# A change to a kernel

A Trainium2 kernel in Tile. Each change is traced through the code before it is run; then its result is given, and at the end why.

## The kernel

This version passes the check below.

~~~python
import math
from contextlib import ExitStack
import concourse.bass as bass
import concourse.tile as tile
from concourse import mybir
from concourse._compat import with_exitstack
from concourse.masks import make_identity
F32 = mybir.dt.float32
F16 = mybir.dt.float16
U32 = mybir.dt.uint32
AF = mybir.ActivationFunctionType
ALU = mybir.AluOpType
AX = mybir.AxisListType
PSUM = bass.MemoryType.PSUM
DRAM = bass.MemoryType.DRAM
D = 512
KC = 4
NH = 16
HD = 32
L = 112
IMG = 257
NT = 118
CAP = 14
WS = 64.0
FS = 32.0
ISQ = 1.0 / math.sqrt(128.0)
PASSES = ((0, 0), (0, 1), (1, 0))
SOON = 144
HALVES = ("msFssFsFmFsmsmFwFwF", "sFFssmwFsFsFsFmFFFwmmFF")
FORD = "KcKQQKOOtoKVVKqVKbVaVV"
T_RU = 3
T_RB = 2
T_FW = 12
T_PE = 3
T_PT = 3
T_PB = 3
T_COS = "VGV"
T_A = "Q01W2"
T_LQ = 3
T_LS = 1
T_LV = -1
T_H3 = 9
class Stream:
    def __init__(self, todo=()):
        self.todo = list(todo)
    def step(self):
        while self.todo:
            try:
                next(self.todo[0])
                return
            except StopIteration:
                self.todo.pop(0)
    def drain(self):
        while self.todo:
            self.step()
def once(f, *args):
    f(*args)
    yield
def also(f, *args):
    f(*args)
    return
    yield
def part(gen):
    if gen:
        next(gen, None)
    yield
@with_exitstack
def whole(ctx, tc, a, NB, out):
    nc = tc.nc
    V, S, G, T = nc.vector, nc.scalar, nc.gpsimd, nc.tensor
    NG = NB // 8
    R = 8 * CAP
    TT = R * NG
    def pool(stack, name, bufs, side=None, space=None):
        kw = {"side": side} if side else {}
        if space:
            kw["space"] = space
        return stack.enter_context(tc.tile_pool(name=name, bufs=bufs, **kw))
    p_k = pool(ctx, "pk", 2, space=PSUM)
    p_o = pool(ctx, "po", 1, space=PSUM)
    dr = pool(ctx, "dr", 1, space=DRAM)
    base = pool(ctx, "base", 1)
    sm = pool(ctx, "sm", 4)
    cL = pool(ctx, "cL", 1)
    wL = pool(ctx, "wL", 2)
    one = ExitStack()
    p_m = pool(one, "pm", 1, space=PSUM)
    p_s = pool(one, "ps", 2, space=PSUM)
    p_a = pool(one, "pa", 1, space=PSUM)
    cp = pool(one, "cl", 1)
    wk = pool(one, "wl", 2)
    two = ExitStack()
    cr = pool(two, "cr", 1, side="right")
    wr_ = pool(two, "wr", 2, side="right")
    mhalf = base.tile([128, 1], F32, name="mhalf")
    G.memset(mhalf, -0.5)
    scores = [base.tile([L, 8], F32, name=f"scores{t}") for t in range(NG)]
    x1d = [dr.tile([L * 8, D], F32, name=f"x1d{t}") for t in range(NG)]
    def raw_tile(p):
        return p.tile([128, D], F32, name="craw", bufs=3)
    def split(dst, src, scale):
        S.activation(dst[0], src, AF.Copy, scale=scale)
        V.scalar_tensor_tensor(dst[1], src, scale, dst[0], ALU.mult, ALU.subtract)
    def load_weight(p, name):
        w2 = p.tile([128, 2, KC, D], F16, name=f"w_{name}")
        for kc in range(KC):
            raw = raw_tile(wr_)
            nc.sync.dma_start(raw, a[name][:, kc])
            split((w2[:, 0, kc], w2[:, 1, kc]), raw, WS)
        return w2
    def bcast(p, name, P, n=D):
        t = p.tile([P, n], F32, name=f"bc_{name}")
        nc.sync.dma_start(t, a[name].broadcast_to([P, n]))
        return t
    def matmul3_steps(ps, hi, lo, w2):
        for kc in range(KC):
            if kc == 2:
                yield
            T.matmul(ps, lhsT=hi[:, kc], rhs=w2[:, 0, kc], start=(kc == 0), stop=False)
            T.matmul(ps, lhsT=hi[:, kc], rhs=w2[:, 1, kc], start=False, stop=False)
            T.matmul(ps, lhsT=lo[:, kc], rhs=w2[:, 0, kc], start=False, stop=(kc == KC - 1))
    def matmul3(*args):
        for _ in matmul3_steps(*args):
            pass
    def kbank():
        return p_k.tile([128, D], F32, name="pk")
    def obank():
        return p_o.tile([128, D], F32, name="po")
    def soon():
        return tc.high_priority(offset=SOON)
    ksI = [cr.tile([128, NH, 128], F16, name=f"ksI{i}") for i in range(2)]
    ksT = cr.tile([128, NH, 128], F16, name="ksT")
    for t in ksI + [ksT]:
        G.memset(t[:, :, 96:128], 0.0)
    for t in ksI:
        G.memset(t[:, :, 96:97], 1.0)
    G.memset(ksT[:, :, 97:98], 1.0)
    kTs = [(cr if i == 2 else cp).tile([128, NH, 384], F16, name=f"kT{i}") for i in range(3)]
    qsP = [cp.tile([L, NH, 128], F16, name=f"qs{i}") for i in range(2)]
    vI = [cp.tile([128, 2, NH, 33], F16, name=f"vI{i}") for i in range(4)]
    vT = [cp.tile([128, 2, NH, 2, 33], F16, name=f"vT{i}") for i in range(2)]
    PW = 4 * L + 16
    pP = [cp.tile([128, 3, 2, PW], F16, name=f"P{i}") for i in range(2)]
    def fill_constants():
        for t in qsP:
            G.memset(t[:, :, 96:128], 0.0)
        for t in vI:
            G.memset(t[:, 0, :, 32:33], 1.0)
            G.memset(t[:, 1, :, 32:33], 0.0)
        for t in vT:
            G.memset(t, 0.0)
            G.memset(t[:, 0, :, 1, 32:33], 1.0)
        for t in pP:
            G.memset(t[:, :, :, 4 * L :], 0.0)
    KCOLS = (0, 32, 64)
    QCOLS = (0, 64, 32)
    def rms_stack(ps, n, bias, w, dst, cols):
        ch, cl, cd = (dst[:n, :, c : c + HD] for c in cols)
        t = wr_.tile([128, NH, HD], F32, name="nrm", bufs=2)[:n]
        tf = t.rearrange("p a b -> p (a b)")
        with soon():
            V.tensor_tensor(tf, ps[:n], bias[:n], ALU.add)
        ss = sm.tile([128, 1], F32, name="ss")
        S.activation(cd, t, AF.Square, accum_out=ss[:n])
        r = sm.tile([128, 1], F32, name="rinv")[:n]
        G.tensor_scalar(r, ss[:n], 1.0 / D, 1e-6 * WS * WS, ALU.mult, ALU.add)
        G.tensor_tensor(r, r, mhalf[:n], ALU.pow)
        if w is None:
            S.activation(ch, t, AF.Copy, scale=r)
            V.scalar_tensor_tensor(cl, t, r, ch, ALU.mult, ALU.subtract)
        else:
            V.scalar_tensor_tensor(tf, tf, r, w[:n], ALU.mult, ALU.mult)
            S.copy(ch, t)
            G.tensor_tensor(cl, t, ch, ALU.subtract)
        V.tensor_copy(cd, ch)
    state = {b: {} for b in range(NB)}
    def load_chunk(b, c):
        craw = raw_tile(wr_)
        nc.sync.dma_start(craw, a["ctxt"][b, c].rearrange("p k n -> p (k n)"))
        chl = wr_.tile([128, 2, KC, 128], F16, name="chl", bufs=4)
        S.copy(chl[:, 0].rearrange("p k n -> p (k n)"), craw)
        V.tensor_tensor(chl[:, 1].rearrange("p k n -> p (k n)"), craw, chl[:, 0].rearrange("p k n -> p (k n)"), ALU.subtract)
        state[b][f"c{c}"] = chl
    def keys(b):
        kT = kTs[b % 3]
        for c in (1, 2, 0):
            chl = state[b][f"c{c}"]
            pk = kbank()
            yield from matmul3_steps(pk, chl[:, 0], chl[:, 1], wki if c else wkt)
            if c == 0:
                ks = ksT
                rms_stack(pk, NT, bkt, nkt, ks, KCOLS)
                nc.sync.dma_start(ks[NT:128].rearrange("p a b -> p (a b)"), lkd[b : b + 1].broadcast_to([10, NH * 128]))
            else:
                ks = ksI[c - 1]
                rms_stack(pk, 128, bki, nki, ks, KCOLS)
            nc.sync.dma_start_transpose(kT[:, :, 128 * c : 128 * c + 128], ks.rearrange("p a b -> p (a b)"))
            yield
    def batch_values(b):
        return [vT[b % 2], vI[2 * (b % 2)], vI[2 * (b % 2) + 1]]
    def values(b):
        for c in (1, 2, 0):
            vt = batch_values(b)[c]
            chl = state[b].pop(f"c{c}")
            pv = kbank()
            yield from matmul3_steps(pv, chl[:, 0], chl[:, 1], wvi if c else wvt)
            if c == 0:
                n, vh, vl = NT, vt[:NT, 0, :, 1, 0:32], vt[:NT, 1, :, 1, 0:32]
                nc.sync.dma_start(vt[NT : NT + 1].rearrange("p u a i b -> p (u a i b)"), lvd[b : b + 1])
            else:
                n, vh, vl = 128, vt[:, 0, :, 0:32], vt[:, 1, :, 0:32]
            pvv = pv[:n].rearrange("p (a b) -> p a b", a=NH)
            with soon():
                S.copy(vh, pvv)
                V.tensor_tensor(vl, pvv, vh, ALU.subtract)
            yield
    def rowpow(x, scale, eps):
        r = sm.tile([L, 1], F32, name="lnr")
        G.tensor_scalar(r, x, scale, eps, ALU.mult, ALU.add)
        G.tensor_tensor(r, r, mhalf[:L], ALU.pow)
        return r
    def layer_norm_stats(t):
        st = sm.tile([L, 6], F32, name="st")
        V.bn_stats(st, t)
        mv = sm.tile([L, 2], F32, name="mv")
        V.bn_aggr(mv, st)
        return mv[:, 0:1], rowpow(mv[:, 1:2], 1.0, 1e-5)
    def split_transpose(p, t, name, bufs):
        hl = wL.tile([L, 2, D], F16, name="hl", bufs=2)
        S.copy(hl[:, 0], t)
        G.tensor_tensor(hl[:, 1], t, hl[:, 0], ALU.subtract)
        tT = p.tile([128, 2, KC, L], F16, name=name, bufs=bufs)
        nc.sync.dma_start_transpose(tT.rearrange("p u k l -> p (u k) l"), hl.rearrange("p u d -> p (u d)"))
        return tT
    def load_queries(b):
        xt = wr_.tile([L, D], F32, name="xt", bufs=2)
        nc.sync.dma_start(xt, a["x"][b])
        m, r = layer_norm_stats(xt)
        V.tensor_scalar(xt, xt, m, r, ALU.subtract, ALU.mult)
        state[b]["xT"] = split_transpose(wr_, xt, "xT", 1)
    def queries(b):
        xT = state[b]["xT"]
        pq = kbank()
        yield from matmul3_steps(pq[:L], xT[:, 0], xT[:, 1], wq)
        qs = qsP[b % 2]
        rms_stack(pq, L, bq, None, qs, QCOLS)
        q1 = state[b]["q1"] = wk.tile([128, NH, L], F16, name="q1", bufs=2)
        nc.sync.dma_start_transpose(q1, qs.rearrange("p a b -> p (a b)"))
        yield
    def maxima(b, g):
        qs, q1, kT = qsP[b % 2], state[b]["q1"], kTs[b % 3]
        for h in range(4 * g, 4 * g + 4, 2):
            pm = p_m.tile([L, 2, 512], F32, name="pm")
            for j in range(2):
                T.matmul(pm[:, j, :384], lhsT=q1[0:96, h + j, :], rhs=kT[0:96, h + j, :], start=True, stop=True)
            V.tensor_reduce(qs[:, h : h + 2, 96:97], pm[:, :, NT:384], AX.X, ALU.max, negate=True)
            V.tensor_reduce(qs[:, h : h + 2, 97:98], pm[:, :, 0:NT], AX.X, ALU.max, negate=True)
            if h % 4 == 2:
                q2 = state[b][f"q2{g}"] = wk.tile([128, 4, L], F16, name="q2", bufs=3)
                nc.sync.dma_start_transpose(q2, qs[:, 4 * g : 4 * g + 4].rearrange("p a b -> p (a b)"))
            yield
    def score(b, g):
        kT, q2 = kTs[b % 3], state[b][f"q2{g}"]
        P = pP[(4 * b + g) % 2]
        for c in range(3):
            ps = p_s.tile([128, 512], F32, name="ps")
            for j in range(4):
                T.matmul(ps[:, L * j : L * j + L], lhsT=kT[:, 4 * g + j, 128 * c : 128 * c + 128], rhs=q2[:, j, :], start=True, stop=True)
            p32 = wk.tile([128, 4 * L], F32, name="p32", bufs=2)
            S.activation(p32, ps[:, : 4 * L], AF.Exp)
            S.activation(P[:, c, 0, : 4 * L], ps[:, : 4 * L], AF.Exp)
            e = G if (g + c) % 2 else V
            e.tensor_tensor(P[:, c, 1, : 4 * L], p32, P[:, c, 0, : 4 * L], ALU.subtract)
            yield
    def weigh(b, g):
        vs = batch_values(b)
        P = pP[(4 * b + g) % 2]
        if g == 0:
            state[b]["ao"] = wL.tile([L, NH, HD], F32, name="ao", bufs=2)
        ao = state[b]["ao"]
        pa = p_a.tile([128, 4, 2, 33], F32, name="pa")
        for j in range(4):
            h = 4 * g + j
            o = L * j
            for c in range(3):
                K = 128 if c else NT + 1
                to = pa[:, j, 0] if c else pa[:, j]
                for n, (u, w) in enumerate(PASSES):
                    T.matmul(to, lhsT=P[:K, c, w, o : o + 128], rhs=vs[c][:K, u, h], start=(j == c == n == 0), stop=(j == 3 and c == n == 2))
        rc = sm.tile([L, 4, 2, 1], F32, name="rc")
        V.reciprocal(rc, pa[:L, :, :, 32:33])
        an = wL.tile([L, 4, 2, HD], F32, name="an", bufs=1)
        V.tensor_tensor(an, pa[:L, :, :, 0:32], rc.broadcast_to([L, 4, 2, HD]), ALU.mult)
        G.tensor_tensor(ao[:, 4 * g : 4 * g + 4], an[:, :, 0], an[:, :, 1], ALU.add)
    def finish(b):
        aT = split_transpose(wL, state[b]["ao"].rearrange("p a b -> p (a b)"), "aT", 1)
        xr = wL.tile([L, D], F32, name="xr", bufs=1)
        nc.sync.dma_start(xr, a["x"][b])
        G.tensor_tensor(xr, xr, crow, ALU.add)
        yield
        po = obank()
        yield from matmul3_steps(po[:L], aT[:, 0], aT[:, 1], wo)
        x1 = xr
        V.scalar_tensor_tensor(x1, po[:L], 1.0 / (WS * WS), xr, ALU.mult, ALU.add)
        nc.sync.dma_start(x1d[b // 8][L * (b % 8) : L * (b % 8) + L], x1)
        m, r = layer_norm_stats(x1)
        hs = wL.tile([L, D], F32, name="hs", bufs=1)
        sc = sm.tile([L, 1], F32, name="sc")
        V.scalar_tensor_tensor(hs, x1, m, wr, ALU.subtract, ALU.mult, accum_out=sc)
        G.tensor_tensor(scores[b // 8][:, b % 8 : b % 8 + 1], sc, r, ALU.mult)
        ab = sm.tile([L, 2], F32, name="ab")
        V.scalar_tensor_tensor(ab[:, 1:2], m, -1.0, r, ALU.mult, ALU.mult)
        V.tensor_scalar(ab[:, 0:1], r, 1.0, 1.0, ALU.mult, ALU.add)
        S.activation(hs, x1, AF.Identity, scale=ab[:, 0:1], bias=ab[:, 1:2])
        nc.sync.dma_start(out[L * b : L * b + L], hs)
        yield
    def ok(b):
        return 0 <= b < NB
    nq = raw_tile(wr_)
    nc.sync.dma_start(nq, a["nq"].broadcast_to([128, D]))
    def key_constants(bias, norm):
        b, n = bcast(cr, bias, 128), bcast(cr, norm, 128)
        G.tensor_scalar(b, b, WS, 0.0, ALU.mult, ALU.add)
        V.scalar_tensor_tensor(n, n, 1.0 / math.sqrt(HD), nq, ALU.mult, ALU.mult)
        return b, n
    lkd = dr.tile([NB, NH * 128], F16, name="lkd")
    lvd = dr.tile([NB, 2 * NH * 66], F16, name="lvd")
    for c in (1, 2):
        load_chunk(0, c)
    wki = load_weight(cr, "kiw")
    bki, nki = key_constants("kib", "nki")
    lraw = raw_tile(wr_).rearrange("p (k n) -> p k n", k=KC)[:, :, :NB]
    nc.sync.dma_start(lraw, a["ctxl"])
    lhl = wr_.tile([128, 2, KC, 128], F16, name="chl", bufs=4)[:, :, :, :NB]
    S.copy(lhl[:, 0], lraw)
    V.tensor_tensor(lhl[:, 1], lraw, lhl[:, 0], ALU.subtract)
    load_chunk(0, 0)
    pl = kbank()
    matmul3(pl[:NB], lhl[:, 0], lhl[:, 1], wki)
    rms_stack(pl, NB, bki, nki, ksI[0], KCOLS)
    nc.sync.dma_start(lkd, ksI[0][:NB].rearrange("p a b -> p (a b)"))
    wkt = load_weight(cr, "kw")
    bkt, nkt = key_constants("kb", "nk")
    for _ in keys(0):
        pass
    load_queries(0)
    wq = load_weight(cr, "qw")
    bq = bcast(cr, "qb", L)
    G.tensor_scalar(bq, bq, WS, 0.0, ALU.mult, ALU.add)
    wvi = load_weight(cr, "viw")
    pl = kbank()
    matmul3(pl[:NB], lhl[:, 0], lhl[:, 1], wvi)
    lvs = vT[1][:NB]
    G.memset(lvs, 0.0)
    G.memset(lvs[:, 0, :, 0, 32:33], 1.0)
    plv = pl[:NB].rearrange("p (a b) -> p a b", a=NH)
    S.copy(lvs[:, 0, :, 0, 0:32], plv)
    V.tensor_tensor(lvs[:, 1, :, 0, 0:32], plv, lvs[:, 0, :, 0, 0:32], ALU.subtract)
    nc.sync.dma_start(lvd, lvs.rearrange("p u a i b -> p (u a i b)"))
    fill_constants()
    for _ in queries(0):
        pass
    wvt = load_weight(cr, "vw")
    for _ in values(0):
        pass
    if NB > 1:
        load_queries(1)
        load_chunk(1, 1)
        load_chunk(1, 2)
    wo = load_weight(cL, "ow")
    wr = bcast(base, "wr", 128)
    bvc = sm.tile([128, 2, KC], F32, name="bvc", bufs=1)
    nc.sync.dma_start(bvc, a["bvcol"])
    bvs = sm.tile([128, KC], F32, name="bvs", bufs=1)
    V.tensor_tensor(bvs, bvc[:, 0], bvc[:, 1], ALU.add)
    V.tensor_scalar_mul(bvs, bvs, WS)
    bvh = sm.tile([128, 2, KC], F16, name="bvh", bufs=1)
    V.tensor_copy(bvh[:, 0], bvs)
    V.tensor_tensor(bvh[:, 1], bvs, bvh[:, 0], ALU.subtract)
    crow = bcast(cL, "ob", L)
    bvx = wL.tile([128, 2, KC, L], F16, name="aT", bufs=1)
    V.tensor_copy(bvx, bvh.unsqueeze(3).broadcast_to([128, 2, KC, L]))
    pc = kbank()
    matmul3(pc[:L], bvx[:, 0], bvx[:, 1], wo)
    V.scalar_tensor_tensor(crow, pc[:L], 1.0 / (WS * WS), crow, ALU.mult, ALU.add)
    wr = wr[:L]
    FH, FKV, I = 16, 8, 2048
    E = {}
    rows, sel, gate, seld = {}, {}, {}, {}
    kF, vF, PT = {}, {}, {}
    ident = base.tile([128, 128], F32, name="ident")
    make_identity(nc, ident)
    boff = base.tile([8, 1], F32, name="boff")
    nc.sync.dma_start(boff, a["f_boff"])
    hT = base.tile([128, 2, KC, TT], F16, name="hT")
    def rms_split_T(x, hl, dst, t):
        ss = sm.tile([R, 1], F32, name="fss")
        S.activation(hl[:, 0], x, AF.Square, accum_out=ss)
        r = rowpow(ss, 1.0 / D, 1e-6)
        S.activation(hl[:, 0], x, AF.Copy, scale=r)
        V.scalar_tensor_tensor(hl[:, 1], x, r, hl[:, 0], ALU.mult, ALU.subtract)
        nc.sync.dma_start_transpose(dst.rearrange("p u k l -> p (u k) l")[:, :, R * t : R * t + R], hl.rearrange("p u d -> p (u d)"))
    def gather_x1(dst, t):
        G.indirect_dma_start(out=dst, out_offset=None, in_=x1d[t], in_offset=bass.IndirectOffsetOnAxis(ap=rows[t][:, 1:2], axis=0))
    def pick(t):
        pt = obank()
        T.transpose(pt[:8, :L], scores[t], ident[:L, :L])
        sc = base.tile([8, L], F32, name="sct")
        V.tensor_copy(sc, pt[:8, :L])
        idx = base.tile([8, 16], U32, name="idx")
        m8 = base.tile([8, 16], F32, name="m8")
        V.max(m8[:, 0:8], sc)
        V.max_index(idx[:, 0:8], m8[:, 0:8], sc)
        V.match_replace(sc, m8[:, 0:8], sc, -3.0e38)
        V.max(m8[:, 8:16], sc)
        V.max_index(idx[:, 8:16], m8[:, 8:16], sc)
        neg = base.tile([8, 16], F32, name="neg")
        V.memset(neg, -1.0e6)
        V.tensor_scalar(neg[:, :CAP], idx[:, :CAP], -1.0, 0.0, ALU.mult, ALU.add)
        srt = base.tile([8, 16], F32, name="srt")
        V.max(srt[:, 0:8], neg)
        V.match_replace(neg, srt[:, 0:8], neg, -2.0e6)
        V.max(srt[:, 8:16], neg)
        pos = base.tile([8, 3, CAP], U32, name="pos")
        V.tensor_scalar(pos[:, 0], srt[:, :CAP], -1.0, 0.0, ALU.mult, ALU.add)
        V.tensor_scalar(pos[:, 1], srt[:, :CAP], -1.0, boff, ALU.mult, ALU.add)
        V.tensor_scalar(pos[:, 2], pos[:, 1], 1.0, float(8 * L * t), ALU.mult, ALU.add)
        idd = dr.tile([3, 8, CAP], U32, name=f"idd{t}")
        nc.sync.dma_start(idd.rearrange("i b k -> b i k"), pos)
        ids = rows[t] = base.tile([R, 3], U32, name=f"ids{t}")
        nc.sync.dma_start(ids, idd.rearrange("i b k -> (b k) i"))
    def select(t, s1, hl):
        gather_x1(s1, t)
        m, r = layer_norm_stats(s1)
        V.tensor_scalar(s1, s1, m, r, ALU.subtract, ALU.mult)
        rms_split_T(s1, hl, hT, t)
        if t < NG - 1:
            seld[t] = dr.tile([R, D], F32, name=f"seld{t}")
            nc.sync.dma_start(seld[t], s1)
        s = sm.tile([R, 1], F32, name="fsc")
        V.scalar_tensor_tensor(hl[:, 0], s1, 1.0, wr, ALU.mult, ALU.mult, accum_out=s)
        gt = gate[t] = base.tile([R, 1], F32, name=f"gate{t}")
        S.activation(gt, s, AF.Exp, scale=-1.0)
        V.tensor_scalar(gt, gt, 1.0, 1.0, ALU.add, ALU.mult)
        V.reciprocal(gt, gt)
    def open_early():
        two.close()
        E["c"] = pool(ctx, "fec", 1, side="right")
        E["w"] = pool(ctx, "few", 2, side="right")
        fc = E["c"]
        ln = E["ln"] = fc.tile([128, 3, KC], F32, name="ln")
        nc.sync.dma_start(ln[:, 0:2], a["f_ln"])
        V.tensor_scalar_mul(ln[:, 2], ln[:, 0], FS * ISQ)
        V.tensor_scalar_mul(ln[:, 0:2], ln[:, 0:2], FS)
        bqk = E["bqk"] = fc.tile([128, FH + FKV], F32, name="bqk")
        nc.sync.dma_start(bqk, a["f_bqk"])
        V.tensor_scalar_mul(bqk[:, :FH], bqk[:, :FH], FS)
        V.tensor_scalar_mul(bqk[:, FH:], bqk[:, FH:], FS * ISQ)
        bv = E["bv"] = fc.tile([2, 2, D], F16, name="bv")
        bl = E["w"].tile([2, 2, D], F16, name="craw", bufs=3)
        for g in range(2):
            raw = raw_tile(E["w"])[:2]
            nc.sync.dma_start(raw, a["f_bv"][:, D * g : D * g + D].broadcast_to([2, D]))
            split((bv[:, g], bl[:, g]), raw, FS)
        nc.sync.dma_start(bv[1:2], bl[1:2])
        E["ones"] = fc.tile([2, R], F16, name="ones")
        V.memset(E["ones"], 1.0)
        E["csT"] = fc.tile([128, 2, TT], F32, name="csT")
        for g in range(2):
            kF[g] = fc.tile([128, 4, 2, TT], F16, name=f"fk{g}")
    order = []
    for name, n, i in (("f_wv", 2, 0), ("f_wk", 2, 2), ("f_wq", 4, 0), ("f_wv", 2, 0)):
        order += [(name, k, g, i) for g in range(n) for k in (0, 2)]
    order += [("f_wo", 2 * k, 0, None) for k in range(8)]
    order += [(name, k, g, 1) for g in range(4) for name in ("f_wg", "f_wu") for k in (0, 2)]
    order += [("f_wd", 2 * k, 0, None) for k in range(8)]
    ready = []
    def fetch():
        if not order:
            return
        name, k, g, i = order.pop(0)
        w2 = E["w"].tile([128, 2, 2, 512], F16, name="fw2", bufs=T_FW)
        for j in range(2):
            raw = raw_tile(E["w"])
            nc.sync.dma_start(raw, a[name][:, k + j, 512 * g : 512 * g + 512])
            hi, lo = w2[:, 0, j], w2[:, 1, j]
            if i is None:
                G.tensor_scalar(hi, raw, FS, 0.0, ALU.mult, ALU.add)
                V.scalar_tensor_tensor(lo, raw, FS, hi, ALU.mult, ALU.subtract)
            else:
                f = E["ln"][:, i, k + j : k + j + 1]
                S.activation(hi, raw, AF.Copy, scale=f)
                V.scalar_tensor_tensor(lo, raw, f, hi, ALU.mult, ALU.subtract)
        ready.append(w2)
    def weights():
        fetch()
        return ready.pop(0)
    def weights2():
        return [weights() for _ in range(2)]
    def positions(t):
        csT = E["csT"]
        cs = E["w"].tile([R, 256], F32, name="cs", bufs=1)
        G.indirect_dma_start(out=cs, out_offset=None, in_=a["f_cs"], in_offset=bass.IndirectOffsetOnAxis(ap=rows[t][:, 0:1], axis=0))
        for i in range(2):
            pt = obank()
            T.transpose(pt[:, :R], cs[:, 128 * i : 128 * i + 128], ident[:R, :R])
            V.tensor_scalar_mul(csT[:, i, R * t : R * t + R], pt[:, :R], 1.0 / FS)
    def colmm(ps, w2, j, rT, lo, hi, start=True, stop=True):
        for kc in range(KC):
            for n, (u, v) in enumerate(PASSES):
                T.matmul(ps, lhsT=w2[kc // 2][:, u, kc % 2, 128 * j : 128 * j + 128], rhs=rT[:, v, kc, lo:hi], start=(start and kc == 0 and n == 0), stop=(stop and kc == KC - 1 and n == 2))
    TA, NA = R * (NG - 1), NG - 1
    def rotate(u, w, cos, sin, hi, lo, eng):
        shape = hi.shape
        nc.sync.dma_start(w[0:64], u[64:128])
        nc.sync.dma_start(w[64:128], u[0:64])
        if len(shape) == 3:
            u, w = (t.rearrange("p (h n) -> p h n", h=shape[1]) for t in (u, w))
        (V if eng == "V" else G).tensor_tensor(u, u, cos, ALU.mult)
        V.tensor_tensor(w, w, sin, ALU.mult)
        G.tensor_tensor(u, u, w, ALU.add)
        S.copy(hi, u)
        G.tensor_tensor(lo, u, hi, ALU.subtract)
    def project(dst, c, w2, j, eng):
        csT = E["csT"]
        ps = kbank()[:, :TA]
        colmm(ps, w2, j, hT, 0, TA)
        u = E["w"].tile([128, TA], F32, name="ru", bufs=T_RU)
        S.activation(u, ps, AF.Identity, bias=E["bqk"][:, c : c + 1])
        w = E["w"].tile([128, TA], F32, name="rw", bufs=T_RU)
        rotate(u, w, csT[:, 0, :TA], csT[:, 1, :TA], dst[:, j, 0, :TA], dst[:, j, 1, :TA], eng)
    def project_last(dst, c, w2, eng):
        cos, sin = (E["csT"][:, i : i + 1, TA:TT].broadcast_to([128, 4, R]) for i in range(2))
        ps = kbank()[:, : 4 * R]
        for j in range(4):
            colmm(ps[:, R * j : R * j + R], w2, j, hT, TA, TT, start=(j == 0), stop=(j == 3))
        u = E["w2"].tile([128, 4 * R], F32, name="rub", bufs=T_RB)
        V.tensor_tensor(u.rearrange("p (h n) -> p h n", h=4), ps.rearrange("p (h n) -> p h n", h=4), E["bqk"][:, c : c + 4].unsqueeze(2).broadcast_to([128, 4, R]), ALU.add)
        w = E["w2"].tile([128, 4 * R], F32, name="rwb", bufs=T_RB)
        rotate(u, w, cos, sin, dst[:, :, 0, TA:TT], dst[:, :, 1, TA:TT], eng)
    def fvalues(g, t, w2):
        if t not in vF:
            vF[t] = (E["c"] if t < NA else E["c2"]).tile([R, 2, 1024], F16, name=f"fv{t}")
        cols = slice(512 * g, 512 * g + 512)
        ps = kbank()[:R]
        T.matmul(ps, lhsT=E["ones"], rhs=E["bv"][:, g], start=True, stop=False)
        for kc in range(KC):
            for m, (u, v) in enumerate(PASSES):
                T.matmul(ps, lhsT=hT[:, u, kc, R * t : R * t + R], rhs=w2[kc // 2][:, v, kc % 2], start=False, stop=(kc == KC - 1 and m == 2))
        S.copy(vF[t][:, 0, cols], ps)
        V.tensor_tensor(vF[t][:, 1, cols], ps, vF[t][:, 0, cols], ALU.subtract)
    kw = {}
    def early():
        for g in range(2):
            w2 = weights2()
            for t in range(NG - 1):
                fvalues(g, t, w2)
        for g in range(2):
            kw[g] = weights2()
            for j in range(4):
                project(kF[g], FH + 4 * g + j, kw[g], j, T_COS[0])
    fin = {}
    def start_finish(b):
        fin[b] = finish(b)
        next(fin[b])
    def start_select(i):
        if i % 8 == 1 and 8 < i < NB:
            pick(i // 8 - 1)
        if i % 8 == 3 and 8 < i < NB:
            select(i // 8 - 1, wL.tile([R, D], F32, name="xr", bufs=1), wL.tile([R, 2, D], F16, name="hl", bufs=2))
    for i in range(NB + 1):
        k, v, q = (keys(i + 1), values(i + 1), queries(i + 1)) if ok(i + 1) else (None,) * 3
        if i == NB - 1:
            open_early()
            for t in range(NG - 1):
                positions(t)
        heavy = {"K": k, "V": v, "Q": q, "O": fin.get(i - 2)}
        light = {
            "c": (load_chunk, i + 1, 0), "a": (load_chunk, i + 2, 1), "b": (load_chunk, i + 2, 2),
            "q": (load_queries, i + 2), "o": (start_finish, i - 1), "t": (start_select, i),
        }
        st = {x: Stream() for x in "mFsw"}
        st["F"].todo = [part(heavy[x]) if x in heavy else also(*light[x]) for x in FORD if x in heavy or ok(light[x][1])]
        if ok(i):
            st["m"].todo = [maxima(i, g) for g in range(4)]
        for half in range(2):
            ab = i if half else i - 1
            if ok(ab):
                gs = (0, 1) if half else (2, 3)
                st["s"].todo += [score(ab, g) for g in gs]
                st["w"].todo += [once(weigh, ab, g) for g in gs]
            for x in HALVES[half]:
                st[x].step()
        for x in "smFw":
            st[x].drain()
    one.close()
    for b in sorted(fin):
        for _ in fin[b]:
            pass
    E["c2"] = pool(ctx, "flc", 1)
    E["w2"] = pool(ctx, "flw", 2)
    p_f = pool(ctx, "pf", 5, space=PSUM)
    fc, fw = E["c2"], E["w2"]
    pick(NG - 1)
    sel[NG - 1] = wL.tile([R, D], F32, name="ao", bufs=2)
    select(NG - 1, sel[NG - 1], wL.tile([R, 2, D], F16, name="hl", bufs=2))
    for _ in range(4):
        fetch()
    early()
    def bank():
        return p_f.tile([128, 512], F32, name="pf")
    maskl, maskr = (fc.tile([R, R], F16, name=f"mask{i}") for i in range(2))
    mraw = E["w"].tile([R, 2, R], F32, name="cs", bufs=1)
    nc.sync.dma_start(mraw, a["f_mask"])
    V.tensor_copy(maskl, mraw[:, 0])
    V.tensor_copy(maskr, mraw[:, 1])
    qa = [fc.tile([128, 4, 2, TT], F16, name=f"fa{g}") for g in range(4)]
    NBA = (NA - 1) * (NA - 1) + NA
    pba = [fc.tile([R, 2, NBA, 128], F16, name=f"pba{i}") for i in range(T_PB)]
    pbb = [fc.tile([R, 2, NG, 128], F16, name=f"pbb{i}") for i in range(T_PB)]
    used = {i + (NA - 1) * j for i in range(NA) for j in range(i + 1)}
    for t in pba:
        G.memset(t[:, :, :, R:], 0.0)
        for k in set(range(NBA)) - used:
            G.memset(t[:, :, k], 0.0)
    for t in pbb:
        G.memset(t[:, :, :, R:], 0.0)
    def softmax(h, i, hi, lo):
        q, k, j = qa[h // 4][:, h % 4], kF[h // 8], h // 2 % 4
        o, e = R * i, R * i + R
        ps = bank()
        for m, (u, v) in enumerate(PASSES):
            T.matmul(ps[:R, :e], lhsT=q[:, u, o:e], rhs=k[:, j, v, :e], start=(m == 0), stop=False)
        T.matmul(ps[:R, o:e], lhsT=maskl, rhs=maskr, start=False, stop=True)
        mx = sm.tile([R, 1], F32, name="fmx")
        V.tensor_reduce(mx, ps[:R, :e], AX.X, ALU.max, negate=True)
        pe = fw.tile([R, TT], F32, name="fpe", bufs=T_PE)
        sd = sm.tile([R, 1], F32, name="fsd")
        S.activation(pe[:, :e], ps[:R, :e], AF.Exp, bias=mx, accum_out=sd)
        V.reciprocal(sd, sd)
        pev = pe[:, :e].rearrange("p (j k) -> p j k", k=R)
        S.activation(hi, pev, AF.Copy, scale=sd)
        V.scalar_tensor_tensor(lo, pev, sd, hi, ALU.mult, ALU.subtract)
    def softmax_a(h, i):
        p = pba[h % T_PB]
        b = slice(i, i + (NA - 1) * i + 1, NA - 1) if i else slice(0, 1)
        softmax(h, i, p[:, 0, b, 0:R], p[:, 1, b, 0:R])
        if i == NA - 1:
            PT[h] = fw.tile([128, 2 * NBA, R], F16, name="fpa", bufs=T_PT)
            nc.sync.dma_start_transpose(PT[h], p.rearrange("p u k l -> p (u k l)"))
    def weigh_a(h):
        v0 = 128 * (h // 2)
        P = PT.pop(h).rearrange("p (u k) l -> p u (k l)", u=2)
        ps = obank()
        for j in range(NA):
            b = R * (j + (NA - 1) * j)
            for m, (u, v) in enumerate(PASSES):
                T.matmul(ps[:, R * j : TA], lhsT=vF[j][:, u, v0 : v0 + 128], rhs=P[:R, v, b : b + TA - R * j], start=(j == 0 and m == 0), stop=(j == NA - 1 and m == 2))
        d = qa[h // 4][:, h % 4]
        S.copy(d[:, 0, :TA], ps[:, :TA])
        V.tensor_tensor(d[:, 1, :TA], ps[:, :TA], d[:, 0, :TA], ALU.subtract)
    def softmax_b(h):
        p = pbb[h % T_PB]
        softmax(h, NG - 1, p[:, 0, :, 0:R], p[:, 1, :, 0:R])
        PT[h] = fw.tile([128, 2 * NG, R], F16, name="fpb", bufs=T_PT)
        nc.sync.dma_start_transpose(PT[h], p.rearrange("p u k l -> p (u k l)"))
    def weigh_b(h, ps):
        v0 = 128 * (h // 2)
        P = PT.pop(h)
        for j in range(NG):
            for m, (u, v) in enumerate(PASSES):
                T.matmul(ps[:, R * (h % 4) : R * (h % 4) + R], lhsT=vF[j][:, u, v0 : v0 + 128], rhs=P[:R, NG * v + j], start=(h % 4 == j == m == 0), stop=(h % 4 == 3 and j == NG - 1 and m == 2))
        if h % 4 == 3:
            d = qa[h // 4]
            pv = ps[:, : 4 * R].rearrange("p (h n) -> p h n", h=4)
            S.copy(d[:, :, 0, TA:TT], pv)
            V.tensor_tensor(d[:, :, 1, TA:TT], pv, d[:, :, 0, TA:TT], ALU.subtract)
    wq2 = {}
    def last_tile():
        positions(NG - 1)
        for g in range(2):
            project_last(kF[g], FH + 4 * g, kw[g], T_COS[2])
            yield
        for g in range(4):
            project_last(qa[g], 4 * g, wq2[g], T_COS[2])
            yield
            if g < 2:
                fvalues(g, NG - 1, weights2())
                yield
    late = last_tile()
    for s in range(-T_LQ, FH - T_LV):
        hq, hs, hv = s + T_LQ, s + T_LS, s + T_LV
        for x in T_A:
            if x == "Q":
                if hq < FH:
                    if hq % 4 == 0:
                        wq2[hq // 4] = weights2()
                    project(qa[hq // 4], hq, wq2[hq // 4], hq % 4, T_COS[1])
            elif x == "W":
                if 0 <= hv < FH:
                    weigh_a(hv)
            elif 0 <= hs < FH and int(x) < NA:
                softmax_a(hs, int(x))
        if s >= T_H3:
            next(late, None)
    for _ in late:
        pass
    for h in range(FH + 2):
        if h < FH:
            softmax_b(h)
        if h >= 2:
            if h % 4 == 2:
                pw = obank()
            weigh_b(h - 2, pw)
    aF = [qa[h // 4][:, h % 4] for h in range(FH)]
    for t, n in zip(range(NG - 1), ("ao", "hs", "xr")):
        sel[t] = wL.tile([R, D], F32, name=n, bufs=2 if n == "ao" else 1)
        nc.sync.dma_start(sel[t], seld[t])
    def rowmm(lhs, done):
        n = len(lhs)
        ws = [weights() for _ in range(n // 2)]
        for t in range(NG):
            ps = bank()[:R]
            for c in range(n):
                for m, (u, v) in enumerate(PASSES):
                    T.matmul(ps, lhsT=lhs[c][:, u, R * t : R * t + R], rhs=ws[c // 2][:, v, c % 2], start=(c == 0 and m == 0), stop=(c == n - 1 and m == 2))
            done(t, ps)
    xf, xf2 = {}, {}
    h2T = base.tile([128, 2, KC, TT], F16, name="hT")
    def after_wo(t, ps):
        if t % 2 == 0:
            xf2[t // 2] = E["c"].tile([R, 2, D], F32, name=f"fv{t // 2}")
        xf[t] = xf2[t // 2][:, t % 2]
        V.scalar_tensor_tensor(xf[t], ps, 1.0 / (FS * FS), sel[t], ALU.mult, ALU.add)
        rms_split_T(xf[t], wL.tile([R, 2, D], F16, name="hl", bufs=2), h2T, t)
    rowmm(aF, after_wo)
    rest = {}
    for t in range(NG):
        xg = fw.tile([R, D], F32, name="fpa", bufs=T_PT)
        gather_x1(xg, t)
        rest[t] = p = (E["c"] if t % 2 else fc).tile([R, D], F32, name=("pba0", "fv2", "fv3", "fk0")[t])
        V.tensor_tensor(p, xf[t], sel[t], ALU.subtract)
        V.scalar_tensor_tensor(p, p, gate[t], sel[t], ALU.mult, ALU.add)
        G.tensor_tensor(p, p, xg, ALU.add)
        V.tensor_scalar_mul(gate[t], gate[t], 1.0 / FS)
    ma = [fc.tile([128, 4, 2, TT], F16, name=f"fa{g}") for g in range(4)]
    mT = [ma[c // 4][:, c % 4] for c in range(16)]
    def gated(c, pg, pu):
        s = fw.tile([128, TT], F32, name="rub", bufs=T_RB)
        S.activation(s, pg[:, :TT], AF.Silu, scale=1.0 / FS)
        m = fw.tile([128, TT], F32, name="rwb", bufs=T_RB)
        V.scalar_tensor_tensor(m, pu[:, :TT], 1.0 / FS, s, ALU.mult, ALU.mult)
        S.copy(mT[c][:, 0], m)
        G.tensor_tensor(mT[c][:, 1], m, mT[c][:, 0], ALU.subtract)
    for g in range(I // 512):
        wg, wu = weights2(), weights2()
        for h in range(2):
            ps = [(kbank(), bank()) for j in range(2)]
            for lo, hi in ((0, TA), (TA, TT)) if g == h == 0 else ((0, TT),):
                for j in range(2):
                    for b, w2 in zip(ps[j], (wg, wu)):
                        colmm(b[:, lo:hi], w2, 2 * h + j, h2T, lo, hi)
            for j in range(2):
                gated(4 * g + 2 * h + j, *ps[j])
    def after_down(t, ps):
        p = fw.tile([R, D], F32, name="fpa", bufs=T_PT)
        V.scalar_tensor_tensor(p, ps, gate[t], rest[t], ALU.mult, ALU.add)
        G.indirect_dma_start(out=out, out_offset=bass.IndirectOffsetOnAxis(ap=rows[t][:, 2:3], axis=0), in_=p, in_offset=None)
    rowmm(mT, after_down)
def _layout(inputs):
    import numpy as np
    g = {k: np.asarray(v) for k, v in inputs.items()}
    ctx = g["ctx_2048"]
    nb = ctx.shape[0]
    tok = np.concatenate([ctx[:, IMG:], ctx[:, : IMG - 1]], axis=1)
    r = {"x": g["x"]}
    tok = np.stack([tok[:, 0:128], tok[:, NT : NT + 128], tok[:, NT + 128 : NT + 256]], axis=1)
    r["ctxt"] = tok.transpose(0, 1, 3, 2).reshape(nb, 3, KC, 128, 128).transpose(0, 1, 3, 2, 4)
    r["ctxl"] = ctx[:, IMG - 1].T.reshape(KC, 128, nb).transpose(1, 0, 2)
    p = "L0_xattn_"
    for s, n in (("qw", "q_w"), ("kw", "k_w"), ("vw", "v_w"), ("kiw", "k_img_w"), ("viw", "v_img_w"), ("ow", "o_w")):
        r[s] = g[p + n].T.reshape(KC, 128, D).transpose(1, 0, 2)
    for s, n in (("qb", "q_b"), ("kb", "k_b"), ("kib", "k_img_b"), ("ob", "o_b"), ("nq", "norm_q_w"), ("nk", "norm_k_w"), ("nki", "norm_k_img_w")):
        r[s] = g[p + n].reshape(1, D)
    r["bvcol"] = np.stack([g[p + "v_b"].reshape(KC, 128).T, g[p + "v_img_b"].reshape(KC, 128).T], axis=1)
    f = "L0_ffn_"
    r["wr"] = g[f + "w_router"].reshape(1, D)
    for s, n in (("f_wq", "wq"), ("f_wk", "wk"), ("f_wv", "wv"), ("f_wo", "wo"), ("f_wg", "w_gate"), ("f_wu", "w_up"), ("f_wd", "w_down")):
        w = g[f + n]
        r[s] = w.reshape(w.shape[0] // 128, 128, w.shape[1]).transpose(1, 0, 2)
    r["f_bqk"] = np.concatenate([g[f + "bq"].reshape(16, 128), g[f + "bk"].reshape(8, 128)], axis=0).T
    r["f_bv"] = g[f + "bv"].reshape(1, 1024)
    r["f_ln"] = np.stack([g[f + "ln1_w"].reshape(KC, 128).T, g[f + "ln2_w"].reshape(KC, 128).T], axis=1)
    inv = 1.0 / np.float32(10000.0) ** (np.arange(0, 128, 2, dtype=np.float32) / np.float32(128))
    ang = np.arange(L, dtype=np.float32)[:, None] * inv.astype(np.float32)
    c, s = np.cos(ang), np.sin(ang)
    r["f_cs"] = np.concatenate([c, c, -s, s], axis=1).astype(np.float32)
    n = 8 * CAP
    r["f_mask"] = np.stack([np.eye(n) * 60000.0, np.triu(np.ones((n, n)), 1) * -60000.0], axis=1).astype(np.float32)
    r["f_boff"] = (np.arange(8) * L).astype(np.float32).reshape(8, 1)
    return {k: np.ascontiguousarray(v) for k, v in r.items()}
def kernel(**inputs):
    import concourse.bacc as _bacc
    from concourse.bass_utils import run_bass_kernel_spmd as _run
    lay = _layout(inputs)
    nb = lay["x"].shape[0]
    nc = _bacc.Bacc("TRN2", target_bir_lowering=False, num_devices=1)
    a = {k: nc.dram_tensor(f"in_{k}", v.shape, mybir.dt.from_np(v.dtype), kind="ExternalInput").ap() for k, v in lay.items()}
    out = nc.dram_tensor("out_0", (nb * L, D), F32, kind="ExternalOutput").ap()
    with tile.TileContext(nc, schedule_with_timeline_sim=True) as tc:
        whole(tc, a, nb, out)
    r = _run(nc, [{f"in_{k}": v for k, v in lay.items()}], core_ids=[0])
    return r.results[0]["out_0"].reshape(nb, L, D)
~~~

## The check

Each version is built for the chip and then run in the instruction-level simulator with its race detector on. The run must end, and the outputs must be finite and agree with the reference within bounds. A version can fail by a data race, a semaphore race, a deadlock, NaN or inf, wrong values, a read of memory that it has not written, or a refusal by the build. The simulator fills memory that was never written with NaN and refuses most reads of bytes that still belong to an earlier tile. Tile gives a tile its slot at its first write; tiles of one tag take their slots in the order in which the code first writes them, while other ready work may be reordered; a deadlock over slots is found when the kernel is built.

## Change 1, to the kernel above

~~~diff
--- before.py
+++ after.py
@@ -28,6 +28,12 @@
 SOON = 144
 HALVES = ("msFssFsFmFsmsmFwFwF", "sFFssmwFsFsFsFmFFFwmmFF")
 FORD = "KcKQQKOOtoKVVKqVKbVaVV"
+T_PL = "VGVGVGVGVGVG"
+T_CL = "VVV"
+T_SM = 0
+T_SE = 0
+T_SW = 0
+T_SO = 0
 T_RU = 3
 T_RB = 2
 T_FW = 12
@@ -104,7 +110,7 @@
     def load_weight(p, name):
         w2 = p.tile([128, 2, KC, D], F16, name=f"w_{name}")
         for kc in range(KC):
-            raw = raw_tile(wr_)
+            raw = stage.pop(0)
             nc.sync.dma_start(raw, a[name][:, kc])
             split((w2[:, 0, kc], w2[:, 1, kc]), raw, WS)
         return w2
@@ -126,8 +132,8 @@
         return p_k.tile([128, D], F32, name="pk")
     def obank():
         return p_o.tile([128, D], F32, name="po")
-    def soon():
-        return tc.high_priority(offset=SOON)
+    def soon(n=SOON):
+        return tc.high_priority(offset=n)
     ksI = [cr.tile([128, NH, 128], F16, name=f"ksI{i}") for i in range(2)]
     ksT = cr.tile([128, NH, 128], F16, name="ksT")
     for t in ksI + [ksT]:
@@ -135,15 +141,19 @@
     for t in ksI:
         G.memset(t[:, :, 96:97], 1.0)
     G.memset(ksT[:, :, 97:98], 1.0)
-    kTs = [(cr if i == 2 else cp).tile([128, NH, 384], F16, name=f"kT{i}") for i in range(3)]
+    kTs = {}
+    def key_tile(i):
+        kTs[i] = (cr if i == 2 else cp).tile([128, NH, 384], F16, name=f"kT{i}")
+    key_tile(0)
+    stage = [t[:, i] for t in (cp.tile([128, 6, D], F32, name="kT1"), cr.tile([128, 6, D], F32, name="kT2")) for i in range(6)]
+    nq = stage.pop()
+    stage = stage[:11] + 4 * stage[7:11]
     qsP = [cp.tile([L, NH, 128], F16, name=f"qs{i}") for i in range(2)]
     vI = [cp.tile([128, 2, NH, 33], F16, name=f"vI{i}") for i in range(4)]
     vT = [cp.tile([128, 2, NH, 2, 33], F16, name=f"vT{i}") for i in range(2)]
     PW = 4 * L + 16
     pP = [cp.tile([128, 3, 2, PW], F16, name=f"P{i}") for i in range(2)]
     def fill_constants():
-        for t in qsP:
-            G.memset(t[:, :, 96:128], 0.0)
         for t in vI:
             G.memset(t[:, 0, :, 32:33], 1.0)
             G.memset(t[:, 1, :, 32:33], 0.0)
@@ -179,7 +189,7 @@
         nc.sync.dma_start(craw, a["ctxt"][b, c].rearrange("p k n -> p (k n)"))
         chl = wr_.tile([128, 2, KC, 128], F16, name="chl", bufs=4)
         S.copy(chl[:, 0].rearrange("p k n -> p (k n)"), craw)
-        V.tensor_tensor(chl[:, 1].rearrange("p k n -> p (k n)"), craw, chl[:, 0].rearrange("p k n -> p (k n)"), ALU.subtract)
+        (G if T_CL[c] == "G" else V).tensor_tensor(chl[:, 1].rearrange("p k n -> p (k n)"), craw, chl[:, 0].rearrange("p k n -> p (k n)"), ALU.subtract)
         state[b][f"c{c}"] = chl
     def keys(b):
         kT = kTs[b % 3]
@@ -253,8 +263,9 @@
             pm = p_m.tile([L, 2, 512], F32, name="pm")
             for j in range(2):
                 T.matmul(pm[:, j, :384], lhsT=q1[0:96, h + j, :], rhs=kT[0:96, h + j, :], start=True, stop=True)
-            V.tensor_reduce(qs[:, h : h + 2, 96:97], pm[:, :, NT:384], AX.X, ALU.max, negate=True)
-            V.tensor_reduce(qs[:, h : h + 2, 97:98], pm[:, :, 0:NT], AX.X, ALU.max, negate=True)
+            with soon(T_SM):
+                V.tensor_reduce(qs[:, h : h + 2, 96:97], pm[:, :, NT:384], AX.X, ALU.max, negate=True)
+                V.tensor_reduce(qs[:, h : h + 2, 97:98], pm[:, :, 0:NT], AX.X, ALU.max, negate=True)
             if h % 4 == 2:
                 q2 = state[b][f"q2{g}"] = wk.tile([128, 4, L], F16, name="q2", bufs=3)
                 nc.sync.dma_start_transpose(q2, qs[:, 4 * g : 4 * g + 4].rearrange("p a b -> p (a b)"))
@@ -267,9 +278,10 @@
             for j in range(4):
                 T.matmul(ps[:, L * j : L * j + L], lhsT=kT[:, 4 * g + j, 128 * c : 128 * c + 128], rhs=q2[:, j, :], start=True, stop=True)
             p32 = wk.tile([128, 4 * L], F32, name="p32", bufs=2)
-            S.activation(p32, ps[:, : 4 * L], AF.Exp)
-            S.activation(P[:, c, 0, : 4 * L], ps[:, : 4 * L], AF.Exp)
-            e = G if (g + c) % 2 else V
+            with soon(T_SE):
+                S.activation(p32, ps[:, : 4 * L], AF.Exp)
+                S.activation(P[:, c, 0, : 4 * L], ps[:, : 4 * L], AF.Exp)
+            e = G if T_PL[3 * g + c] == "G" else V
             e.tensor_tensor(P[:, c, 1, : 4 * L], p32, P[:, c, 0, : 4 * L], ALU.subtract)
             yield
     def weigh(b, g):
@@ -288,9 +300,11 @@
                 for n, (u, w) in enumerate(PASSES):
                     T.matmul(to, lhsT=P[:K, c, w, o : o + 128], rhs=vs[c][:K, u, h], start=(j == c == n == 0), stop=(j == 3 and c == n == 2))
         rc = sm.tile([L, 4, 2, 1], F32, name="rc")
-        V.reciprocal(rc, pa[:L, :, :, 32:33])
+        with soon(T_SW):
+            V.reciprocal(rc, pa[:L, :, :, 32:33])
         an = wL.tile([L, 4, 2, HD], F32, name="an", bufs=1)
-        V.tensor_tensor(an, pa[:L, :, :, 0:32], rc.broadcast_to([L, 4, 2, HD]), ALU.mult)
+        with soon(T_SW):
+            V.tensor_tensor(an, pa[:L, :, :, 0:32], rc.broadcast_to([L, 4, 2, HD]), ALU.mult)
         G.tensor_tensor(ao[:, 4 * g : 4 * g + 4], an[:, :, 0], an[:, :, 1], ALU.add)
     def finish(b):
         aT = split_transpose(wL, state[b]["ao"].rearrange("p a b -> p (a b)"), "aT", 1)
@@ -301,7 +315,8 @@
         po = obank()
         yield from matmul3_steps(po[:L], aT[:, 0], aT[:, 1], wo)
         x1 = xr
-        V.scalar_tensor_tensor(x1, po[:L], 1.0 / (WS * WS), xr, ALU.mult, ALU.add)
+        with soon(T_SO):
+            V.scalar_tensor_tensor(x1, po[:L], 1.0 / (WS * WS), xr, ALU.mult, ALU.add)
         nc.sync.dma_start(x1d[b // 8][L * (b % 8) : L * (b % 8) + L], x1)
         m, r = layer_norm_stats(x1)
         hs = wL.tile([L, D], F32, name="hs", bufs=1)
@@ -316,8 +331,6 @@
         yield
     def ok(b):
         return 0 <= b < NB
-    nq = raw_tile(wr_)
-    nc.sync.dma_start(nq, a["nq"].broadcast_to([128, D]))
     def key_constants(bias, norm):
         b, n = bcast(cr, bias, 128), bcast(cr, norm, 128)
         G.tensor_scalar(b, b, WS, 0.0, ALU.mult, ALU.add)
@@ -325,28 +338,36 @@
         return b, n
     lkd = dr.tile([NB, NH * 128], F16, name="lkd")
     lvd = dr.tile([NB, 2 * NH * 66], F16, name="lvd")
-    for c in (1, 2):
-        load_chunk(0, c)
+    load_chunk(0, 1)
     wki = load_weight(cr, "kiw")
-    bki, nki = key_constants("kib", "nki")
     lraw = raw_tile(wr_).rearrange("p (k n) -> p k n", k=KC)[:, :, :NB]
     nc.sync.dma_start(lraw, a["ctxl"])
     lhl = wr_.tile([128, 2, KC, 128], F16, name="chl", bufs=4)[:, :, :, :NB]
     S.copy(lhl[:, 0], lraw)
     V.tensor_tensor(lhl[:, 1], lraw, lhl[:, 0], ALU.subtract)
-    load_chunk(0, 0)
+    load_chunk(0, 2)
+    nc.sync.dma_start(nq, a["nq"].broadcast_to([128, D]))
+    bki, nki = key_constants("kib", "nki")
+    bkt, nkt = key_constants("kb", "nk")
     pl = kbank()
     matmul3(pl[:NB], lhl[:, 0], lhl[:, 1], wki)
-    rms_stack(pl, NB, bki, nki, ksI[0], KCOLS)
-    nc.sync.dma_start(lkd, ksI[0][:NB].rearrange("p a b -> p (a b)"))
+    ksL = pP[1].rearrange("p c u w -> p (c u w)")[:, : NH * 128].rearrange("p (a b) -> p a b", a=NH)
+    G.memset(ksL[:NB, :, 96:128], 0.0)
+    G.memset(ksL[:NB, :, 96:97], 1.0)
+    rms_stack(pl, NB, bki, nki, ksL, KCOLS)
+    nc.sync.dma_start(lkd, ksL[:NB].rearrange("p a b -> p (a b)"))
+    load_chunk(0, 0)
     wkt = load_weight(cr, "kw")
-    bkt, nkt = key_constants("kb", "nk")
     for _ in keys(0):
         pass
     load_queries(0)
     wq = load_weight(cr, "qw")
     bq = bcast(cr, "qb", L)
     G.tensor_scalar(bq, bq, WS, 0.0, ALU.mult, ALU.add)
+    for t in qsP:
+        G.memset(t[:, :, 96:128], 0.0)
+    for _ in queries(0):
+        pass
     wvi = load_weight(cr, "viw")
     pl = kbank()
     matmul3(pl[:NB], lhl[:, 0], lhl[:, 1], wvi)
@@ -358,8 +379,6 @@
     V.tensor_tensor(lvs[:, 1, :, 0, 0:32], plv, lvs[:, 0, :, 0, 0:32], ALU.subtract)
     nc.sync.dma_start(lvd, lvs.rearrange("p u a i b -> p (u a i b)"))
     fill_constants()
-    for _ in queries(0):
-        pass
     wvt = load_weight(cr, "vw")
     for _ in values(0):
         pass
@@ -368,7 +387,7 @@
         load_chunk(1, 1)
         load_chunk(1, 2)
     wo = load_weight(cL, "ow")
-    wr = bcast(base, "wr", 128)
+    wr = bcast(base, "wr", 128)[:L]
     bvc = sm.tile([128, 2, KC], F32, name="bvc", bufs=1)
     nc.sync.dma_start(bvc, a["bvcol"])
     bvs = sm.tile([128, KC], F32, name="bvs", bufs=1)
@@ -383,7 +402,8 @@
     pc = kbank()
     matmul3(pc[:L], bvx[:, 0], bvx[:, 1], wo)
     V.scalar_tensor_tensor(crow, pc[:L], 1.0 / (WS * WS), crow, ALU.mult, ALU.add)
-    wr = wr[:L]
+    key_tile(1)
+    key_tile(2)
     FH, FKV, I = 16, 8, 2048
     E = {}
     rows, sel, gate, seld = {}, {}, {}, {}
~~~

### Trace

1. The hunks in order.
 - New constants: `T_PL`, `T_CL`, and `T_SM`, `T_SE`, `T_SW`, `T_SO` at 0.
 - `load_weight` takes `raw` from `stage.pop(0)` instead of the `craw` ring.
 - `soon` takes an offset.
 - `kTs` becomes a dict. Tile 0 is made at once. Tags `kT1` and `kT2` first carry F32 staging tiles, and `nq` is the last slice.
 - The `qsP` memsets leave `fill_constants`.
 - `load_chunk` and `score` pick their engine from strings.
 - `maxima`, `score`, `weigh` and `finish` wrap instructions in `soon(0)`.
 - The prologue loads chunks in the order 1, `lhl`, 2, 0. `nq` is loaded later, and `key_constants` for text moves up.
 - The image-last-token keys are built in `ksL`, a view of `pP[1]`, instead of `ksI[0]`.
 - `queries(0)` moves ahead of the `viw` load.
 - `wr` is sliced at creation, and `key_tile(1)` and `key_tile(2)` come before the main loop.

2. Does the staging list last? Two tiles times six slices give 12. `stage.pop()` removes index 11 for `nq`, leaving 0..10. `stage[:11] + 4 * stage[7:11]` has 11 + 16 = 27 entries. Six calls (kiw, kw, qw, viw, vw, ow) at four pops each use 24, so three entries remain and no pop fails. `load_weight` reads `stage` when called, after its final assignment.

3. Which bytes does each pop reach? kiw takes 0,1,2,3; kw takes 4,5,6,7; qw takes 8,9,10,7; viw, vw and ow each take 8,9,10,7. Slice 11 is never among them, so `nq` stays intact. The first reuse is qw's kc=3 load into slice 7 after kw's kc=3. `split` reads that slice on ScalarE and VectorE earlier in code, and both accesses are on the same tile, so Tile's access history gives the DMA its WAR waits. Do these waits form a cycle? The kw split needs only its own DMA and writes `w_kw`, so nothing later feeds it.

4. Sizes. A staging tile is 6·512·4 = 12288 bytes per partition, and a key tile is 16·384·2 = 12288. The tags do not grow. `t[:, i]` is [128, 512] F32, matching `a[name][:, kc]` and the [128, D] shape that `split` needs.

5. Handover of the `kT1` and `kT2` slots (bufs=1). The last accesses to the staging tiles are the splits of ow and, for `nq`, the two `key_constants` calls. All stand before `key_tile(1)` in code. The new kT1 is first written by the transpose in `keys(1)` in trip i=0, and kT2 by `keys(2)` in trip i=1. No later code touches `nq` or `stage`, so the slot wait can always be met. Each key tile is fully rewritten: c = 1, 2, 0 cover columns 128..255, 256..383 and 0..127 on all 128 partitions before `maxima` reads `:384`. `keys(0)` uses `kTs[0]`, made early. `kTs[1]` and `kTs[2]` exist before any lookup, since the generator bodies for batches 1 and 2 start only inside the loop.

6. Is `nq` written before it is read? `nc.sync.dma_start(nq, ...)` precedes `bki, nki = key_constants(...)`. Both calls stand before the keys that use their results.

7. `ksL`. `pP[1]` is [128,3,2,464], since 4·112+16 = 464, so the flat row has 2784 elements. The first 2048 reshape to [16,128]. Rows :NB get zeros in 96:128, then 1.0 in column 96. `rms_stack` fills 0:32, 32:64 and 64:96. The DMA to `lkd` therefore reads only written elements, with the same values `ksI[0]` carried (0 in column 97). The Square scratch goes to `cd` = columns 64..95 and is overwritten by `V.tensor_copy(cd, ch)`.

8. Does `ksL` residue harm P? `fill_constants` writes columns 448..463 of all six (c,u) rows after the `lkd` DMA in code, overlapping `ksL`, so it is ordered by WAR. `score(0,1)` writes 0..447 on all 128 partitions for each c and u. `weigh` reads o..o+127 with the largest o = 336, ending at 463. Every element read has been replaced.

9. The moved `queries(0)`. The whole of `qs` is transposed: columns 0..95 come from `rms_stack`, 96..127 from the memset now placed directly before the call. `qsP[1]` is cleared there too, before `queries(1)`. `fill_constants` no longer clears `qsP`, which is needed only once. `xT`, `wq` and `bq` exist. `kbank` has two slots, each freed by its reader; `queries(0)` drains its bank before `pl` for viw comes up.

10. The `chl` ring of four: c1, lhl, c2, c0. The fifth tile is `load_chunk(1, 1)`, after `values(0)`, and the last read of `lhl` is the viw matmul, also earlier. The next two tiles need two free slots; c1 (read by `values(0)`) and `lhl` can both be freed. For `craw` (3 slots) each tile is read at once by its cast and subtract, and the long-lived `nq` is gone from it, so pressure falls.

11. Engine strings. `T_PL[3 * g + c]` runs over indices 0..11 with G on odd ones. 3g+c has the parity of g+c, so the choice is identical: g=0,c=0 is V; g=1,c=2 is index 5, G; g=3,c=2 is index 11, G. The operands `p32` and P are in SBUF, legal for GpSimd. `T_CL` is all V.

12. `soon(0)`. The call is the existing `high_priority` with offset 0. Its treatment of zero is not printed. It affects priority only, while dependencies come from access history, so values cannot change; a rejection of 0 would be a build matter that nothing printed suggests. The wrapped instructions keep their code order, including the first writes of the `p32` slots.

13. `wr = bcast(base, "wr", 128)[:L]` has the same rows that both users take (L = R = 112). The tiles closed by `two.close()` at i = NB-1 include kT2. Its last use comes from a batch with b%3==2; NB is not printed, but this part of the schedule is unaltered by the diff.

14. Weighing. The riskiest new accesses are the second tile on `kT1`/`kT2` after its staging use, closed by `key_tile(1)` standing after `load_weight(cL, "ow")`, and `ksL` inside `pP[1]`, closed by `score`'s full write plus `fill_constants`. No fault was found; the leftover doubt is the zero offset and slot scheduling. The forecast is a pass.

Verdict before the run: it passes the check (chance of passing: 90 in 100).

### Result

The version passed the check.

## Why change 1 passed

A near version read memory that it had not written, or went out of bounds:

~~~text
RuntimeError: Attempt to read data for sbuf tensor qs0_118 (id: 17) accessed memory that's partially uninitialized
~~~

From that version to this one:

~~~diff
--- before.py
+++ after.py
@@ -155,6 +155,4 @@
     pP = [cp.tile([128, 3, 2, PW], F16, name=f"P{i}") for i in range(2)]
     def fill_constants():
-        for t in qsP:
-            G.memset(t[:, :, 96:128], 0.0)
         for t in vI:
             G.memset(t[:, 0, :, 32:33], 1.0)
@@ -367,4 +365,6 @@
     bq = bcast(cr, "qb", L)
     G.tensor_scalar(bq, bq, WS, 0.0, ALU.mult, ALU.add)
+    for t in qsP:
+        G.memset(t[:, :, 96:128], 0.0)
     for _ in queries(0):
         pass
~~~

The easiest place to break was the move of `queries(0)` ahead of `fill_constants()`. `queries` ends in `nc.sync.dma_start_transpose(q1, qs.rearrange("p a b -> p (a b)"))`, which reads all 128 columns per head. `rms_stack` with `QCOLS` writes only 0..95. Columns 96..127 come solely from `G.memset(t[:, :, 96:128], 0.0)`, and `maxima` adds 96 and 97 later.

The near version left that memset in `fill_constants`, so the first transpose read unwritten columns. Its message names `qs0_118`, which is `qsP[0]`, as "partially uninitialized". The only difference to this version is that the memset loop now stands just before `queries(0)`. The rule, that a DMA transpose may read only written bytes of its SBUF source, comes from the check and the message. `maxima` uses only `q1[0:96]`, so no printed matmul reads the stray rows of `q1`. Harm from the near version on a chip is therefore unlikely (not run).

The other new accesses hold too. `ksL` takes its constants from its own memsets before its DMA to `lkd`. The staging tiles have their last uses before `key_tile(1)` and `key_tile(2)`.

The trace in hindsight. The forecast was right. Step 9 decided it: it split `qs` into columns 0..95 from `rms_stack` and 96..127 from the moved memset, exactly the bytes the near version lacked. Steps 2, 3, 5, 7 and 8 closed the other new storage; recounted, 27 staging entries against 24 pops, 12288 bytes per tile and 2784 elements per row of `pP[1]` stand. Step 5 is loose: the `ow` splits are the last ones only on the second staging tile, while the first tile (slices 0..5) is last read by the `kw` splits of slices 4 and 5, also before `key_tile(1)`. Step 12 rested on the unprinted treatment of `high_priority` with offset 0; the pass shows the build accepts it. Step 13 left NB open, as it is not printed. Step 14 ranked `kT1`/`kT2` and `ksL` as riskiest and did not name the `qs` columns, though step 9 had closed them. The pass also settles its doubt about slot scheduling.

To carry over. When a call is moved ahead of a shared constant-fill routine, list every column its full-width DMA transposes read, including padding that later matmuls ignore, and check that each is written ahead of the transpose, either inside the call or before the call's new place.
